# A change to a kernel

A Trainium2 kernel in Tile for eight cores. Each change is traced through the code before it is run; then its result is given, and at the end why.

## The inputs

From the reference program:

~~~python
kernel_name = 'mk_adaln_ffn_d1_seqx_r4_2280d0'
~~~

The reference program's inputs, by name, type and shape, before any split over the cores:

~~~text
x: bfloat16 [64, 64, 512]
cond_2048: bfloat16 [64, 512]
L0_cond_coupling: bfloat16 [512, 512]
L0_cond_bias: bfloat16 [512]
L0_ffn_gate_w: bfloat16 [8, 512]
L0_ffn_gate_bias: bfloat16 [8]
L0_ffn_shared_gw: bfloat16 [1408, 512]
L0_ffn_shared_dw: bfloat16 [512, 704]
L0_ffn_up_w: bfloat16 [8, 704, 512]
L0_ffn_down_w: bfloat16 [8, 512, 352]
~~~

## The kernel

This version passes the check below.

~~~python
import concourse.bass as bass
from concourse import mybir
from concourse.masks import make_identity
F32 = mybir.dt.float32
BF = mybir.dt.bfloat16
U32 = mybir.dt.uint32
AF = mybir.ActivationFunctionType
OP = mybir.AluOpType
DT, EPS, ALPHA, BETA, CL = 0.01, 0.08, 0.7, 0.8, 20.0
T = 64
GROUPS = [16, 16, 16, 12, 4]
ALL = [list(range(8))]
def input_shard_spec():
    c = ("core_a", "core_b", "hbm")
    return {"x": (c, None, None), "cond_2048": (c, None)}
def kernel(tc, ins, outs):
    nc = tc.nc
    V, S, G, PE = nc.vector, nc.scalar, nc.gpsimd, nc.tensor
    x, cond, out = ins["x"], ins["cond_2048"], outs[0]
    H = DT
    cs = [H / 2, H / 2, H, H / 6]
    a1, a2 = H / 2 * EPS, H * EPS
    with tc.sbuf_pool(name="const", bufs=1) as cp, tc.sbuf_pool(name="wk", bufs=3) as wk, \
         tc.sbuf_pool(name="fw", bufs=3) as fw, tc.sbuf_pool(name="grp", bufs=2) as gp, \
         tc.psum_pool(name="ps", bufs=1) as pp, tc.psum_pool(name="gu", bufs=2) as pgu, \
         tc.psum_pool(name="acc", bufs=1) as pacc, tc.psum_pool(name="misc", bufs=2) as pm:
        CT = cp.tile([128, 4, 512], BF, name="CT")
        nc.sync.dma_start_transpose(out=CT[:], in_=ins["L0_cond_coupling"][:, :])
        XT = cp.tile([128, 4, 512], BF, name="XT")
        nc.sync.dma_start_transpose(out=XT[:], in_=x[:, :, :].rearrange("b t n -> (b t) n"))
        cb = cp.tile([8, 512], BF, name="cb")
        nc.scalar.dma_start(out=cb[:], in_=cond[:, :])
        bb = cp.tile([4, 128], BF, name="bb")
        nc.scalar.dma_start(out=bb[:], in_=ins["L0_cond_bias"].rearrange("(a b) -> a b", b=128))
        gwb = cp.tile([8, 512], BF, name="gwb")
        nc.scalar.dma_start(out=gwb[:], in_=ins["L0_ffn_gate_w"][:, :])
        gbias = cp.tile([128, 8], BF, name="gbias")
        nc.gpsimd.dma_start(out=gbias[:], in_=ins["L0_ffn_gate_bias"].rearrange("(o e) -> o e", o=1).to_broadcast([128, 8]))
        SGT = cp.tile([128, 4, 1408], BF, name="SGT")
        nc.sync.dma_start_transpose(out=SGT[:], in_=ins["L0_ffn_shared_gw"][:, :])
        UPT = [cp.tile([128, 4, 704], BF, name=f"UPT{e}") for e in range(8)]
        DNT = [cp.tile([128, 3, 512], BF, name=f"DNT{e}") for e in range(8)]
        for e in range(8):
            nc.sync.dma_start_transpose(out=UPT[e][:], in_=ins["L0_ffn_up_w"][e, :, :])
            for j in range(3):
                w = 128 if j < 2 else 96
                if j < 2:
                    nc.sync.dma_start_transpose(out=DNT[e][:, j:j + 1, :], in_=ins["L0_ffn_down_w"][e, :, j * 128:j * 128 + 128])
        SDT = cp.tile([128, 6, 512], BF, name="SDT")
        for j in range(5):
            nc.sync.dma_start_transpose(out=SDT[:, j:j + 1, :], in_=ins["L0_ffn_shared_dw"][:, j * 128:j * 128 + 128])
        identf = cp.tile([128, 128], F32, name="identf")
        make_identity(nc, identf[:])
        identb = cp.tile([128, 128], BF, name="identb")
        V.tensor_copy(identb[:], identf[:])
        rag = cp.tile([128, 8, 4, 96], BF, name="rag")
        for e in range(8):
            nc.scalar.dma_start(out=rag[:, e, :, :], in_=ins["L0_ffn_down_w"][e, :, 256:352].rearrange("(a p) h -> p a h", p=128))
        rags = cp.tile([128, 4, 64], BF, name="rags")
        nc.scalar.dma_start(out=rags[:], in_=ins["L0_ffn_shared_dw"][:, 640:704].rearrange("(a p) h -> p a h", p=128))
        cbf = cp.tile([8, 512], F32, name="cbf")
        V.tensor_copy(cbf[:], cb[:])
        bbf = cp.tile([4, 128], F32, name="bbf")
        V.tensor_copy(bbf[:], bb[:])
        gwf = cp.tile([8, 512], F32, name="gwf")
        V.tensor_copy(gwf[:], gwb[:])
        gbf = cp.tile([128, 8], F32, name="gbf")
        V.tensor_copy(gbf[:], gbias[:])
        ps0 = pm.tile([128, 512], F32, name="mps")
        for k in range(4):
            PE.transpose(ps0[:, k * 8:k * 8 + 8], cbf[:, k * 128:(k + 1) * 128], identf[:8, :8])
        q = cp.tile([128, 4, 8], F32, name="q0")
        V.tensor_copy(q[:], ps0[:, 0:32].rearrange("p (a b) -> p a b", a=4))
        ps1 = pm.tile([128, 512], F32, name="mps")
        PE.transpose(ps1[:, 0:4], bbf[:, :], identf[:4, :4])
        biasT = cp.tile([128, 4], F32, name="biasT")
        V.tensor_copy(biasT[:], ps1[:, 0:4])
        ps2 = pm.tile([128, 512], F32, name="mps")
        for k in range(4):
            PE.transpose(ps2[:, k * 8:k * 8 + 8], gwf[:, k * 128:(k + 1) * 128], identf[:8, :8])
        GWT = cp.tile([128, 4, 8], F32, name="GWT")
        V.tensor_copy(GWT[:], ps2[:, 0:32].rearrange("p (a b) -> p a b", a=4))
        DR = cp.tile([128, T, 4, 8], F32, name="DR")
        for k in range(4):
            G.tensor_scalar(DR[:, :, k, :].rearrange("p t b -> p b t"), XT[:, k, :].rearrange("p (b t) -> p b t", t=T), biasT[:, k:k + 1], None, OP.add)
        iota8i = cp.tile([128, 8], mybir.dt.int32, name="iota8i")
        G.iota(iota8i[:], pattern=[[1, 8]], base=0, channel_multiplier=0)
        iota8 = cp.tile([128, 8], F32, name="iota8")
        V.tensor_copy(iota8[:], iota8i[:])
        for e in range(8):
            psr = pm.tile([128, 512], BF, name="mps")
            for a in range(4):
                PE.transpose(psr[:96, a * 128:(a + 1) * 128], rag[:, e, a, :], identb[:])
            nc.any.tensor_copy(DNT[e][:96, 2, :], psr[:96, :])
        psr = pm.tile([128, 512], BF, name="mps")
        for a in range(4):
            PE.transpose(psr[:64, a * 128:(a + 1) * 128], rags[:, a, :], identb[:])
        nc.any.tensor_copy(SDT[:64, 5, :], psr[:64, :])
        p = q
        QF = None
        def sh(name, dt=F32, pool=wk):
            return pool.tile([128, 4, 8], dt, name=name)
        def stt(o, i0, sc, i1, op0=OP.mult, op1=OP.add):
            V.scalar_tensor_tensor(o[:], i0[:], sc, i1[:], op0, op1)
        def pool_axpy(dst, a, sc, b):
            t_ = sh("ptmp")
            G.tensor_scalar(t_[:], a[:], sc, None, OP.mult)
            G.tensor_tensor(dst[:], t_[:], b[:], OP.add)
        def step(t, q, p, qdst):
            d = DR[:, t, :, :]
            g = sh("g")
            G.tensor_tensor(g[:], d, p[:], OP.subtract)
            D1 = sh("D1")
            pool_axpy(D1, g, H / 2, q)
            w = sh("w")
            wt = sh("wt")
            G.tensor_scalar(wt[:], p[:], -BETA, ALPHA, OP.mult, OP.add)
            G.tensor_tensor(w[:], wt[:], q[:], OP.add)
            ps_ = [p]
            qs = [q]
            Ds = [D1]
            for s in range(4):
                qc = qs[s]
                th = sh("th", BF)
                S.activation(th[:], qc[:], AF.Tanh)
                ic = [pp.tile([128, n, 8], F32, name=f"ic{i}") for i, n in enumerate((1, 1, 2))]
                ch = [(0, 1), (1, 2), (2, 4)]
                for i, (lo, hi) in enumerate(ch):
                    for m in range(lo, hi):
                        for k in range(4):
                            PE.matmul(ic[i][:, m - lo, :], CT[:, k, m * 128:(m + 1) * 128], th[:, k, :], start=(k == 0), stop=(k == 3))
                u = sh("u")
                stt(u, qc, -1.0 / 3, qc, OP.mult, OP.mult)
                v = sh("v")
                stt(v, u, 1.0, qc, OP.add, OP.mult)
                A = sh("A")
                if s < 3:
                    stt(A, v, cs[s], Ds[s])
                else:
                    stt(A, v, cs[s], E)
                qn = sh("qn")
                for i, (lo, hi) in enumerate(ch):
                    V.scalar_tensor_tensor(qn[:, lo:hi, :], ic[i][:], cs[s], A[:, lo:hi, :], OP.mult, OP.add)
                if s < 3:
                    pn = sh(f"p{s + 2}")
                    pool_axpy(pn, w, a1 if s < 2 else a2, p)
                    gg = sh("gg")
                    G.tensor_tensor(gg[:], d, pn[:], OP.subtract)
                    ps_.append(pn)
                    if s < 2:
                        D = sh("D")
                        pool_axpy(D, gg, cs[s + 1], q)
                        Ds.append(D)
                    else:
                        e1 = sh("e1")
                        pool_axpy(e1, qs[2], 2.0, qs[1])
                        e2 = sh("e2")
                        G.tensor_tensor(e2[:], e1[:], q[:], OP.subtract)
                        e3 = sh("e3")
                        G.tensor_tensor(e3[:], e2[:], qn[:], OP.add)
                        e4 = sh("e4")
                        G.tensor_scalar(e4[:], gg[:], H / 6, None, OP.mult)
                        E = sh("E")
                        pool_axpy(E, e3, 1.0 / 3, e4)
                    w = sh("w")
                    wt = sh("wt")
                    G.tensor_scalar(wt[:], pn[:], -BETA, ALPHA, OP.mult, OP.add)
                    G.tensor_tensor(w[:], wt[:], qn[:], OP.add)
                qs.append(qn)
            f1 = sh("f1")
            pool_axpy(f1, ps_[2], 2.0, ps_[1])
            f2 = sh("f2")
            G.tensor_tensor(f2[:], f1[:], ps_[3][:], OP.add)
            f3 = sh("f3")
            G.tensor_tensor(f3[:], f2[:], p[:], OP.subtract)
            f4 = sh("f4")
            G.tensor_scalar(f4[:], w[:], H / 6 * EPS, None, OP.mult)
            f5 = sh("f5")
            pool_axpy(f5, f3, 1.0 / 3, f4)
            pnext = sh("pnext")
            G.tensor_scalar(pnext[:], f5[:], CL, -CL, OP.min, OP.max)
            V.tensor_scalar(qdst[:], qs[4][:], CL, -CL, OP.min, OP.max)
            return pnext
        every_out = out[:, :, :].rearrange("(r b) t n -> t b r n", b=8)
        xtok = x[:, :, :].rearrange("b t n -> t b n")
        def ffn(t0, ts, QF):
            n = ts * 8
            xn = gp.tile([128, 512], BF, name="xn")
            for i in range(ts):
                nc.scalar.dma_start(out=xn[i * 8:i * 8 + 8, :], in_=x[:, t0 + i, :])
            QB = gp.tile([128, 4, 128], BF, name="QB")
            G.tensor_copy(QB[:, :, :n], QF[:, :, :n])
            lg = pm.tile([128, 512], F32, name="mps")
            for k in range(4):
                PE.matmul(lg[:n, 0:8], QF[:, k, :n], GWT[:, k, :], start=(k == 0), stop=(k == 3))
            ex = gp.tile([128, 8], F32, name="ex")
            S.activation(ex[:n], lg[:n, 0:8], AF.Exp, scale=-1.0)
            ex1 = gp.tile([128, 8], F32, name="ex1")
            V.tensor_scalar(ex1[:n], ex[:n], 1.0, None, OP.add)
            sc = gp.tile([128, 8], F32, name="sc")
            V.reciprocal(sc[:n], ex1[:n])
            sb = gp.tile([128, 8], F32, name="sb")
            V.tensor_tensor(sb[:n], sc[:n], gbf[:n], OP.add)
            mx = gp.tile([128, 8], F32, name="mx")
            V.max(mx[:n], sb[:n])
            mi = gp.tile([128, 8], U32, name="mi")
            V.max_index(mi[:n], mx[:n], sb[:n])
            mif = gp.tile([128, 2], F32, name="mif")
            V.tensor_copy(mif[:n], mi[:n, 0:2])
            o1 = gp.tile([128, 8], F32, name="o1")
            V.scalar_tensor_tensor(o1[:n], iota8[:n], mif[:n, 0:1], sc[:n], OP.is_equal, OP.mult)
            o2 = gp.tile([128, 8], F32, name="o2")
            V.scalar_tensor_tensor(o2[:n], iota8[:n], mif[:n, 1:2], sc[:n], OP.is_equal, OP.mult)
            wsum = gp.tile([128, 1], F32, name="wsum")
            ws = gp.tile([128, 8], F32, name="ws")
            V.tensor_tensor(ws[:n], o1[:n], o2[:n], OP.add)
            V.reduce_sum(wsum[:n], ws[:n], axis=mybir.AxisListType.X)
            wr = gp.tile([128, 1], F32, name="wr")
            V.reciprocal(wr[:n], wsum[:n])
            we = gp.tile([128, 8], BF, name="we")
            V.tensor_scalar(we[:n], ws[:n], wr[:n, 0:1], None, OP.mult)
            WE = gp.tile([128, 8, 128], BF, name="WE")
            for hf in range(2):
                wps = pm.tile([128, 512], F32, name="mps")
                for e in range(4):
                    ee = hf * 4 + e
                    PE.matmul(wps[:, e * 128:e * 128 + n], we[:n, ee:ee + 1].to_broadcast([n, 128]), identb[:n, :n], start=True, stop=True)
                S.activation(WE[:, hf * 4:hf * 4 + 4, :n], wps[:].rearrange("p (a b) -> p a b", a=4)[:, :, :n], AF.Copy)
            acc = pacc.tile([128, 512], F32, name="acc")
            jobs = []
            for j in range(6):
                w = 128 if j < 5 else 64
                jobs.append((SGT, 704 + j * 128, j * 128, w, SDT[:w, j, :], None))
            for e in range(8):
                for j in range(3):
                    w = 128 if j < 2 else 96
                    jobs.append((UPT[e], j * 128, 352 + j * 128, w, DNT[e][:w, j, :], e))
            for i, (W, go, uo, w, dn, e) in enumerate(jobs):
                gu = pgu.tile([128, 2, 128], F32, name="gu")
                for hf, o in ((0, go), (1, uo)):
                    for k in range(4):
                        PE.matmul(gu[:w, hf, :n], W[:, k, o:o + w], QB[:, k, :n], start=(k == 0), stop=(k == 3))
                tg = fw.tile([128, 128], F32, name="tg")
                S.activation(tg[:w, :n], gu[:w, 0, :n], AF.Tanh, scale=0.5)
                z = fw.tile([128, 128], F32, name="z")
                V.scalar_tensor_tensor(z[:w, :n], tg[:w, :n], 1.0, gu[:w, 0, :n], OP.add, OP.mult)
                h = fw.tile([128, 128], BF, name="h")
                V.scalar_tensor_tensor(h[:w, :n], z[:w, :n], 0.5, gu[:w, 1, :n], OP.mult, OP.mult)
                if e is not None:
                    h2 = fw.tile([128, 128], BF, name="h2")
                    G.tensor_tensor(h2[:w, :n], h[:w, :n], WE[:w, e, :n], OP.mult)
                    h = h2
                PE.matmul(acc[:n, :], h[:w, :n], dn, start=(i == 0), stop=(i == len(jobs) - 1))
            res = gp.tile([128, 512], BF, name="res")
            V.tensor_tensor(res[:n], acc[:n], xn[:n], OP.add)
            every = gp.tile([128, 8, 512], BF, name="every")
            with tc.collective(replica_groups=ALL, shared_outs=[every[:n]], sems=1) as cc:
                (recv,) = cc.sems
                inc = cc.remote_dma_broadcast_einops(every[:n], res[:n], remote_sem=recv, repeat="R p f -> S p R f")
                cc.wait_inc(recv, inc, acquire=[every[:n]])
            for i in range(ts):
                nc.sync.dma_start(out=every_out[t0 + i], in_=every[i * 8:i * 8 + 8, :, :])
        t0 = 0
        pend = None
        for ts in GROUPS:
            QF = gp.tile([128, 4, 128], F32, name="QF", bufs=3)
            for t in range(t0, t0 + ts):
                qdst = QF[:, :, (t - t0) * 8:(t - t0) * 8 + 8]
                p = step(t, q, p, qdst)
                q = qdst
            if pend:
                ffn(*pend)
            pend = (t0, ts, QF)
            t0 += ts
        ffn(*pend)
~~~

## The check

Each version is built for the chip and then run in the instruction-level simulator with its race detector on. The run must end, and the outputs must be finite and agree with the reference within bounds. A version can fail by a data race, a semaphore race, a deadlock, NaN or inf, wrong values, a read of memory that it has not written, or a refusal by the build. The simulator fills memory that was never written with NaN and refuses most reads of bytes that still belong to an earlier tile. Tile gives a tile its slot at its first write; tiles of one tag take their slots in the order in which the code first writes them, while other ready work may be reordered; a deadlock over slots is found when the kernel is built.

## Change 1, to the kernel above

~~~diff
--- before.py
+++ after.py
@@ -1,3 +1,4 @@
+import numpy as np
 import concourse.bass as bass
 from concourse import mybir
 from concourse.masks import make_identity
@@ -6,24 +7,60 @@
 U32 = mybir.dt.uint32
 AF = mybir.ActivationFunctionType
 OP = mybir.AluOpType
-DT, EPS, ALPHA, BETA, CL = 0.01, 0.08, 0.7, 0.8, 20.0
+ET = mybir.EngineType
+H, EPS, ALPHA, BETA, CL = 0.01, 0.08, 0.7, 0.8, 20.0
+SHIFT = ALPHA / BETA
 T = 64
 GROUPS = [16, 16, 16, 12, 4]
 ALL = [list(range(8))]
+CS = [H / 2, H / 2, H, H / 6]
+def linear_forms():
+    e = np.eye(6)
+    d, p, q, q2, q3, q4 = e
+    a1, a2 = H / 2 * EPS, H * EPS
+    p2 = p + a1 * (q - BETA * p)
+    p3 = p + a1 * (q2 - BETA * p2)
+    p4 = p + a2 * (q3 - BETA * p3)
+    g1 = H / 2 * (d - p)
+    d2 = q + H / 2 * (d - p2)
+    d3 = q + H * (d - p3)
+    en = (q2 + 2 * q3 - q) / 3 + H / 6 * (d - p4)
+    pn = (p2 + 2 * p3 + p4 - p) / 3 + a2 / 6 * (q4 - BETA * p4)
+    return np.stack([g1, d2, d3, en, pn])
+LF = linear_forms()
+KU = [-c / 3 for c in CS]
+KV = [CS[0] + 1.0, CS[1], CS[2], CS[3] + 1.0 / 3]
 def input_shard_spec():
     c = ("core_a", "core_b", "hbm")
     return {"x": (c, None, None), "cond_2048": (c, None)}
+class Tasks:
+    def __init__(self):
+        self.q = {"pe": [], "act": [], "dve": [], "pool": []}
+        self.now = 0
+    def add(self, eng, cost, fn, deps=()):
+        t = {"cost": cost, "fn": fn, "deps": list(deps), "at": None}
+        self.q[eng].append(t)
+        return t
+    def run(self, eng, budget):
+        Q = self.q[eng]
+        while Q and Q[0]["cost"] <= budget and all(d["at"] is not None and d["at"] < self.now for d in Q[0]["deps"]):
+            t = Q.pop(0)
+            t["fn"]()
+            t["at"] = self.now
+            budget -= t["cost"]
+    def flush(self):
+        while any(self.q.values()):
+            self.now += 1
+            for e in ("pe", "act", "dve", "pool"):
+                self.run(e, 2000)
 def kernel(tc, ins, outs):
     nc = tc.nc
     V, S, G, PE = nc.vector, nc.scalar, nc.gpsimd, nc.tensor
     x, cond, out = ins["x"], ins["cond_2048"], outs[0]
-    H = DT
-    cs = [H / 2, H / 2, H, H / 6]
-    a1, a2 = H / 2 * EPS, H * EPS
     with tc.sbuf_pool(name="const", bufs=1) as cp, tc.sbuf_pool(name="wk", bufs=3) as wk, \
-         tc.sbuf_pool(name="fw", bufs=3) as fw, tc.sbuf_pool(name="grp", bufs=2) as gp, \
-         tc.psum_pool(name="ps", bufs=1) as pp, tc.psum_pool(name="gu", bufs=2) as pgu, \
-         tc.psum_pool(name="acc", bufs=1) as pacc, tc.psum_pool(name="misc", bufs=2) as pm:
+         tc.sbuf_pool(name="fw", bufs=4) as fw, tc.sbuf_pool(name="grp", bufs=2) as gp, \
+         tc.psum_pool(name="ps", bufs=1) as pp, tc.psum_pool(name="gu", bufs=3) as pgu, \
+         tc.psum_pool(name="acc", bufs=1) as pacc, tc.psum_pool(name="misc", bufs=1) as pm:
         CT = cp.tile([128, 4, 512], BF, name="CT")
         nc.sync.dma_start_transpose(out=CT[:], in_=ins["L0_cond_coupling"][:, :])
         XT = cp.tile([128, 4, 512], BF, name="XT")
@@ -38,17 +75,15 @@
         nc.gpsimd.dma_start(out=gbias[:], in_=ins["L0_ffn_gate_bias"].rearrange("(o e) -> o e", o=1).to_broadcast([128, 8]))
         SGT = cp.tile([128, 4, 1408], BF, name="SGT")
         nc.sync.dma_start_transpose(out=SGT[:], in_=ins["L0_ffn_shared_gw"][:, :])
+        SDT = cp.tile([128, 6, 512], BF, name="SDT")
+        for j in range(5):
+            nc.sync.dma_start_transpose(out=SDT[:, j:j + 1, :], in_=ins["L0_ffn_shared_dw"][:, j * 128:j * 128 + 128])
         UPT = [cp.tile([128, 4, 704], BF, name=f"UPT{e}") for e in range(8)]
         DNT = [cp.tile([128, 3, 512], BF, name=f"DNT{e}") for e in range(8)]
         for e in range(8):
             nc.sync.dma_start_transpose(out=UPT[e][:], in_=ins["L0_ffn_up_w"][e, :, :])
-            for j in range(3):
-                w = 128 if j < 2 else 96
-                if j < 2:
-                    nc.sync.dma_start_transpose(out=DNT[e][:, j:j + 1, :], in_=ins["L0_ffn_down_w"][e, :, j * 128:j * 128 + 128])
-        SDT = cp.tile([128, 6, 512], BF, name="SDT")
-        for j in range(5):
-            nc.sync.dma_start_transpose(out=SDT[:, j:j + 1, :], in_=ins["L0_ffn_shared_dw"][:, j * 128:j * 128 + 128])
+            for j in range(2):
+                nc.sync.dma_start_transpose(out=DNT[e][:, j:j + 1, :], in_=ins["L0_ffn_down_w"][e, :, j * 128:j * 128 + 128])
         identf = cp.tile([128, 128], F32, name="identf")
         make_identity(nc, identf[:])
         identb = cp.tile([128, 128], BF, name="identb")
@@ -66,167 +101,123 @@
         V.tensor_copy(gwf[:], gwb[:])
         gbf = cp.tile([128, 8], F32, name="gbf")
         V.tensor_copy(gbf[:], gbias[:])
-        ps0 = pm.tile([128, 512], F32, name="mps")
+        mps = pm.tile([128, 512], F32, name="mps")
         for k in range(4):
-            PE.transpose(ps0[:, k * 8:k * 8 + 8], cbf[:, k * 128:(k + 1) * 128], identf[:8, :8])
-        q = cp.tile([128, 4, 8], F32, name="q0")
-        V.tensor_copy(q[:], ps0[:, 0:32].rearrange("p (a b) -> p a b", a=4))
-        ps1 = pm.tile([128, 512], F32, name="mps")
-        PE.transpose(ps1[:, 0:4], bbf[:, :], identf[:4, :4])
-        biasT = cp.tile([128, 4], F32, name="biasT")
-        V.tensor_copy(biasT[:], ps1[:, 0:4])
-        ps2 = pm.tile([128, 512], F32, name="mps")
+            PE.transpose(mps[:, k * 8:k * 8 + 8], cbf[:, k * 128:(k + 1) * 128], identf[:8, :8])
+        PE.transpose(mps[:, 32:36], bbf[:, :], identf[:4, :4])
         for k in range(4):
-            PE.transpose(ps2[:, k * 8:k * 8 + 8], gwf[:, k * 128:(k + 1) * 128], identf[:8, :8])
+            PE.transpose(mps[:, 64 + k * 8:72 + k * 8], gwf[:, k * 128:(k + 1) * 128], identf[:8, :8])
+        qraw0 = cp.tile([128, 4, 8], F32, name="qraw0")
+        V.tensor_copy(qraw0[:], mps[:, 0:32].rearrange("p (a b) -> p a b", a=4))
+        p0 = cp.tile([128, 32], F32, name="p0")
+        V.tensor_scalar(p0[:], mps[:, 0:32], -SHIFT, None, OP.add)
+        biasS = cp.tile([128, 4], F32, name="biasS")
+        V.tensor_scalar(biasS[:], mps[:, 32:36], -SHIFT, None, OP.add)
         GWT = cp.tile([128, 4, 8], F32, name="GWT")
-        V.tensor_copy(GWT[:], ps2[:, 0:32].rearrange("p (a b) -> p a b", a=4))
-        DR = cp.tile([128, T, 4, 8], F32, name="DR")
-        for k in range(4):
-            G.tensor_scalar(DR[:, :, k, :].rearrange("p t b -> p b t"), XT[:, k, :].rearrange("p (b t) -> p b t", t=T), biasT[:, k:k + 1], None, OP.add)
+        V.tensor_copy(GWT[:], mps[:, 64:96].rearrange("p (a b) -> p a b", a=4))
+        Q3 = [cp.tile([128, 4, 8, 4], F32, name=f"Q3_{i}") for i in range(6)]
+        for t_ in Q3:
+            V.memset(t_[:], 0.0)
+        DL = [cp.tile([128, 5, 32, 4], F32, name=f"DL{i}") for i in range(2)]
+        for t_ in DL:
+            G.memset(t_[:], 0.0)
+            for s in range(4):
+                G.memset(t_[:, s, :, 0:1], KU[s])
+                G.memset(t_[:, s, :, 2:3], KV[s])
+        CO = {}
+        for nm, col in (("p", 1), ("q", 2), ("q2", 3), ("q3", 4)):
+            CO[nm] = cp.tile([128, 5, 32], F32, name=f"co_{nm}")
+            for s in range(5):
+                V.memset(CO[nm][:, s, :], float(LF[s, col]))
+        DD = cp.tile([128, T, 5, 32], F32, name="DD")
+        G.memset(DD[:, :, 4, :], 0.0)
+        for s in range(4):
+            for k in range(4):
+                eng = (V, G)[k % 2]
+                eng.tensor_scalar(DD[:, :, s, k * 8:k * 8 + 8].rearrange("p t b -> p b t"), XT[:, k, :].rearrange("p (b t) -> p b t", t=T),
+                                  biasS[:, k:k + 1], float(LF[s, 0]), OP.add, OP.mult)
         iota8i = cp.tile([128, 8], mybir.dt.int32, name="iota8i")
         G.iota(iota8i[:], pattern=[[1, 8]], base=0, channel_multiplier=0)
         iota8 = cp.tile([128, 8], F32, name="iota8")
         V.tensor_copy(iota8[:], iota8i[:])
-        for e in range(8):
-            psr = pm.tile([128, 512], BF, name="mps")
-            for a in range(4):
-                PE.transpose(psr[:96, a * 128:(a + 1) * 128], rag[:, e, a, :], identb[:])
-            nc.any.tensor_copy(DNT[e][:96, 2, :], psr[:96, :])
-        psr = pm.tile([128, 512], BF, name="mps")
-        for a in range(4):
-            PE.transpose(psr[:64, a * 128:(a + 1) * 128], rags[:, a, :], identb[:])
-        nc.any.tensor_copy(SDT[:64, 5, :], psr[:64, :])
-        p = q
-        QF = None
-        def sh(name, dt=F32, pool=wk):
-            return pool.tile([128, 4, 8], dt, name=name)
-        def stt(o, i0, sc, i1, op0=OP.mult, op1=OP.add):
-            V.scalar_tensor_tensor(o[:], i0[:], sc, i1[:], op0, op1)
-        def pool_axpy(dst, a, sc, b):
-            t_ = sh("ptmp")
-            G.tensor_scalar(t_[:], a[:], sc, None, OP.mult)
-            G.tensor_tensor(dst[:], t_[:], b[:], OP.add)
-        def step(t, q, p, qdst):
-            d = DR[:, t, :, :]
-            g = sh("g")
-            G.tensor_tensor(g[:], d, p[:], OP.subtract)
-            D1 = sh("D1")
-            pool_axpy(D1, g, H / 2, q)
-            w = sh("w")
-            wt = sh("wt")
-            G.tensor_scalar(wt[:], p[:], -BETA, ALPHA, OP.mult, OP.add)
-            G.tensor_tensor(w[:], wt[:], q[:], OP.add)
-            ps_ = [p]
-            qs = [q]
-            Ds = [D1]
-            for s in range(4):
-                qc = qs[s]
-                th = sh("th", BF)
-                S.activation(th[:], qc[:], AF.Tanh)
-                ic = [pp.tile([128, n, 8], F32, name=f"ic{i}") for i, n in enumerate((1, 1, 2))]
-                ch = [(0, 1), (1, 2), (2, 4)]
-                for i, (lo, hi) in enumerate(ch):
-                    for m in range(lo, hi):
-                        for k in range(4):
-                            PE.matmul(ic[i][:, m - lo, :], CT[:, k, m * 128:(m + 1) * 128], th[:, k, :], start=(k == 0), stop=(k == 3))
-                u = sh("u")
-                stt(u, qc, -1.0 / 3, qc, OP.mult, OP.mult)
-                v = sh("v")
-                stt(v, u, 1.0, qc, OP.add, OP.mult)
-                A = sh("A")
-                if s < 3:
-                    stt(A, v, cs[s], Ds[s])
-                else:
-                    stt(A, v, cs[s], E)
-                qn = sh("qn")
-                for i, (lo, hi) in enumerate(ch):
-                    V.scalar_tensor_tensor(qn[:, lo:hi, :], ic[i][:], cs[s], A[:, lo:hi, :], OP.mult, OP.add)
-                if s < 3:
-                    pn = sh(f"p{s + 2}")
-                    pool_axpy(pn, w, a1 if s < 2 else a2, p)
-                    gg = sh("gg")
-                    G.tensor_tensor(gg[:], d, pn[:], OP.subtract)
-                    ps_.append(pn)
-                    if s < 2:
-                        D = sh("D")
-                        pool_axpy(D, gg, cs[s + 1], q)
-                        Ds.append(D)
-                    else:
-                        e1 = sh("e1")
-                        pool_axpy(e1, qs[2], 2.0, qs[1])
-                        e2 = sh("e2")
-                        G.tensor_tensor(e2[:], e1[:], q[:], OP.subtract)
-                        e3 = sh("e3")
-                        G.tensor_tensor(e3[:], e2[:], qn[:], OP.add)
-                        e4 = sh("e4")
-                        G.tensor_scalar(e4[:], gg[:], H / 6, None, OP.mult)
-                        E = sh("E")
-                        pool_axpy(E, e3, 1.0 / 3, e4)
-                    w = sh("w")
-                    wt = sh("wt")
-                    G.tensor_scalar(wt[:], pn[:], -BETA, ALPHA, OP.mult, OP.add)
-                    G.tensor_tensor(w[:], wt[:], qn[:], OP.add)
-                qs.append(qn)
-            f1 = sh("f1")
-            pool_axpy(f1, ps_[2], 2.0, ps_[1])
-            f2 = sh("f2")
-            G.tensor_tensor(f2[:], f1[:], ps_[3][:], OP.add)
-            f3 = sh("f3")
-            G.tensor_tensor(f3[:], f2[:], p[:], OP.subtract)
-            f4 = sh("f4")
-            G.tensor_scalar(f4[:], w[:], H / 6 * EPS, None, OP.mult)
-            f5 = sh("f5")
-            pool_axpy(f5, f3, 1.0 / 3, f4)
-            pnext = sh("pnext")
-            G.tensor_scalar(pnext[:], f5[:], CL, -CL, OP.min, OP.max)
-            V.tensor_scalar(qdst[:], qs[4][:], CL, -CL, OP.min, OP.max)
-            return pnext
         every_out = out[:, :, :].rearrange("(r b) t n -> t b r n", b=8)
-        xtok = x[:, :, :].rearrange("b t n -> t b n")
+        TK = Tasks()
+        def weight_tasks():
+            for e in range(9):
+                psr = {}
+                w = 96 if e < 8 else 64
+                def tr(e=e, psr=psr, w=w):
+                    psr["t"] = pm.tile([128, 512], BF, name="mps")
+                    for a in range(4):
+                        src = rag[:, e, a, :] if e < 8 else rags[:, a, :]
+                        PE.transpose(psr["t"][:w, a * 128:(a + 1) * 128], src, identb[:])
+                def ev(lo, e=e, psr=psr, w=w):
+                    dst = DNT[e][:w, 2, lo:lo + 256] if e < 8 else SDT[:w, 5, lo:lo + 256]
+                    S.activation(dst, psr["t"][:w, lo:lo + 256], AF.Copy)
+                a_ = TK.add("pe", 250, tr, [prev_ev] if e else [])
+                TK.add("act", 310, lambda f=ev: f(0), [a_])
+                prev_ev = TK.add("act", 310, lambda f=ev: f(256), [a_])
+            return prev_ev
         def ffn(t0, ts, QF):
             n = ts * 8
+            L = {}
             xn = gp.tile([128, 512], BF, name="xn")
             for i in range(ts):
-                nc.scalar.dma_start(out=xn[i * 8:i * 8 + 8, :], in_=x[:, t0 + i, :])
+                nc.sync.dma_start(out=xn[i * 8:i * 8 + 8, :], in_=x[:, t0 + i, :])
             QB = gp.tile([128, 4, 128], BF, name="QB")
-            G.tensor_copy(QB[:, :, :n], QF[:, :, :n])
-            lg = pm.tile([128, 512], F32, name="mps")
-            for k in range(4):
-                PE.matmul(lg[:n, 0:8], QF[:, k, :n], GWT[:, k, :], start=(k == 0), stop=(k == 3))
-            ex = gp.tile([128, 8], F32, name="ex")
-            S.activation(ex[:n], lg[:n, 0:8], AF.Exp, scale=-1.0)
-            ex1 = gp.tile([128, 8], F32, name="ex1")
-            V.tensor_scalar(ex1[:n], ex[:n], 1.0, None, OP.add)
-            sc = gp.tile([128, 8], F32, name="sc")
-            V.reciprocal(sc[:n], ex1[:n])
-            sb = gp.tile([128, 8], F32, name="sb")
-            V.tensor_tensor(sb[:n], sc[:n], gbf[:n], OP.add)
-            mx = gp.tile([128, 8], F32, name="mx")
-            V.max(mx[:n], sb[:n])
-            mi = gp.tile([128, 8], U32, name="mi")
-            V.max_index(mi[:n], mx[:n], sb[:n])
-            mif = gp.tile([128, 2], F32, name="mif")
-            V.tensor_copy(mif[:n], mi[:n, 0:2])
-            o1 = gp.tile([128, 8], F32, name="o1")
-            V.scalar_tensor_tensor(o1[:n], iota8[:n], mif[:n, 0:1], sc[:n], OP.is_equal, OP.mult)
-            o2 = gp.tile([128, 8], F32, name="o2")
-            V.scalar_tensor_tensor(o2[:n], iota8[:n], mif[:n, 1:2], sc[:n], OP.is_equal, OP.mult)
-            wsum = gp.tile([128, 1], F32, name="wsum")
-            ws = gp.tile([128, 8], F32, name="ws")
-            V.tensor_tensor(ws[:n], o1[:n], o2[:n], OP.add)
-            V.reduce_sum(wsum[:n], ws[:n], axis=mybir.AxisListType.X)
-            wr = gp.tile([128, 1], F32, name="wr")
-            V.reciprocal(wr[:n], wsum[:n])
-            we = gp.tile([128, 8], BF, name="we")
-            V.tensor_scalar(we[:n], ws[:n], wr[:n, 0:1], None, OP.mult)
-            WE = gp.tile([128, 8, 128], BF, name="WE")
+            for c in range(2):
+                tqb = TK.add("act", 310, lambda c=c: S.activation(QB[:, 2 * c:2 * c + 2, :n], QF[:, 2 * c:2 * c + 2, :n], AF.Copy))
+            def tl(nm, shape, dt=F32):
+                L[nm] = gp.tile(shape, dt, name=nm)
+                return L[nm]
+            def gate():
+                L["lg"] = pm.tile([128, 512], F32, name="mps")
+                for k in range(4):
+                    PE.matmul(L["lg"][:n, 0:8], QF[:, k, :n], GWT[:, k, :], start=(k == 0), stop=(k == 3))
+            def gact():
+                S.activation(tl("lt", [128, 8])[:n], L["lg"][:n, 0:8], AF.Tanh, scale=0.5)
+                S.activation(tl("ls", [128, 8])[:n], L["lg"][:n, 0:8], AF.Silu)
+            steps = [
+                lambda: V.tensor_scalar(tl("lm", [128, 8])[:n], L["lg"][:n, 0:8], -1.0, None, OP.min),
+                lambda: V.tensor_scalar(tl("mk", [128, 8])[:n], L["lg"][:n, 0:8], -1.0, None, OP.is_lt),
+                lambda: V.reciprocal(tl("lr", [128, 8])[:n], L["lm"][:n]),
+                lambda: V.tensor_scalar(tl("s1", [128, 8])[:n], L["lt"][:n], 0.5, 0.5, OP.mult, OP.add),
+                lambda: V.tensor_tensor(tl("s2", [128, 8])[:n], L["ls"][:n], L["lr"][:n], OP.mult),
+                lambda: V.tensor_tensor(tl("s3", [128, 8])[:n], L["s2"][:n], L["s1"][:n], OP.subtract),
+                lambda: V.tensor_tensor(tl("s4", [128, 8])[:n], L["s3"][:n], L["mk"][:n], OP.mult),
+                lambda: V.tensor_tensor(tl("sc", [128, 8])[:n], L["s4"][:n], L["s1"][:n], OP.add),
+                lambda: V.tensor_tensor(tl("sb", [128, 8])[:n], L["sc"][:n], gbf[:n], OP.add),
+                lambda: V.max(tl("mx", [128, 8])[:n], L["sb"][:n]),
+                lambda: V.max_index(tl("mi", [128, 8], U32)[:n], L["mx"][:n], L["sb"][:n]),
+                lambda: V.tensor_copy(tl("mif", [128, 2])[:n], L["mi"][:n, 0:2]),
+                lambda: V.scalar_tensor_tensor(tl("o1", [128, 8])[:n], iota8[:n], L["mif"][:n, 0:1], L["sc"][:n], OP.is_equal, OP.mult),
+                lambda: V.scalar_tensor_tensor(tl("o2", [128, 8])[:n], iota8[:n], L["mif"][:n, 1:2], L["sc"][:n], OP.is_equal, OP.mult),
+                lambda: V.tensor_tensor(tl("ws", [128, 8])[:n], L["o1"][:n], L["o2"][:n], OP.add),
+                lambda: V.reduce_sum(tl("wsum", [128, 1])[:n], L["ws"][:n], axis=mybir.AxisListType.X),
+                lambda: V.reciprocal(tl("wr", [128, 1])[:n], L["wsum"][:n]),
+                lambda: V.tensor_scalar(tl("we", [128, 8], BF)[:n], L["ws"][:n], L["wr"][:n, 0:1], None, OP.mult),
+            ]
+            tg0 = TK.add("pe", 400, gate, [tqb] + ([self_prev["misc"]] if self_prev["misc"] else []))
+            tga = TK.add("act", 220, gact, [tg0])
+            prev = tga
+            for f in steps:
+                prev = TK.add("dve", 80, f, [prev] if prev is tga else [tga])
+            tl("WE", [128, 8, 128], BF)
+            tcp = prev
             for hf in range(2):
-                wps = pm.tile([128, 512], F32, name="mps")
-                for e in range(4):
-                    ee = hf * 4 + e
-                    PE.matmul(wps[:, e * 128:e * 128 + n], we[:n, ee:ee + 1].to_broadcast([n, 128]), identb[:n, :n], start=True, stop=True)
-                S.activation(WE[:, hf * 4:hf * 4 + 4, :n], wps[:].rearrange("p (a b) -> p a b", a=4)[:, :, :n], AF.Copy)
-            acc = pacc.tile([128, 512], F32, name="acc")
+                def wmm(hf=hf):
+                    L["wps"] = pm.tile([128, 512], F32, name="mps")
+                    for e in range(4):
+                        ee = hf * 4 + e
+                        PE.matmul(L["wps"][:, e * 128:e * 128 + n], L["we"][:n, ee:ee + 1].to_broadcast([n, 128]), identb[:n, :n], start=True, stop=True)
+                tm_ = TK.add("pe", 220, wmm, [tcp])
+                for e2 in range(2):
+                    def wcp(hf=hf, e2=e2):
+                        S.activation(L["WE"][:, hf * 4 + e2 * 2:hf * 4 + e2 * 2 + 2, :n],
+                                     L["wps"][:].rearrange("p (a b) -> p a b", a=4)[:, e2 * 2:e2 * 2 + 2, :n], AF.Copy)
+                    tcp = TK.add("act", 310, wcp, [tm_])
+            self_prev["misc"] = tcp
+            tWE = tcp
             jobs = []
             for j in range(6):
                 w = 128 if j < 5 else 64
@@ -235,41 +226,175 @@
                 for j in range(3):
                     w = 128 if j < 2 else 96
                     jobs.append((UPT[e], j * 128, 352 + j * 128, w, DNT[e][:w, j, :], e))
+            nj = len(jobs)
+            st = [dict() for _ in jobs]
+            dn_t = []
+            def down_task(i, W, w, dn, e):
+                def down():
+                    if i == 0:
+                        L["acc"] = pacc.tile([128, 512], F32, name="acc")
+                    PE.matmul(L["acc"][:n, :], st[i]["h"][:w, :n], dn, start=(i == 0), stop=(i == nj - 1))
+                deps = [st[i]["th"]]
+                if i == 0 and self_prev["acc"]:
+                    deps.append(self_prev["acc"])
+                st[i]["td"] = TK.add("pe", 220, down, deps)
+            LAG = 3
             for i, (W, go, uo, w, dn, e) in enumerate(jobs):
-                gu = pgu.tile([128, 2, 128], F32, name="gu")
-                for hf, o in ((0, go), (1, uo)):
+                d0 = [tqb]
+                hist = self_prev["h"]
+                if len(hist) >= 3:
+                    d0.append(hist[-3])
+                def mmg(i=i, W=W, o=go, w=w):
+                    st[i]["gu"] = pgu.tile([128, 2, 128], F32, name="gu")
                     for k in range(4):
-                        PE.matmul(gu[:w, hf, :n], W[:, k, o:o + w], QB[:, k, :n], start=(k == 0), stop=(k == 3))
-                tg = fw.tile([128, 128], F32, name="tg")
-                S.activation(tg[:w, :n], gu[:w, 0, :n], AF.Tanh, scale=0.5)
-                z = fw.tile([128, 128], F32, name="z")
-                V.scalar_tensor_tensor(z[:w, :n], tg[:w, :n], 1.0, gu[:w, 0, :n], OP.add, OP.mult)
-                h = fw.tile([128, 128], BF, name="h")
-                V.scalar_tensor_tensor(h[:w, :n], z[:w, :n], 0.5, gu[:w, 1, :n], OP.mult, OP.mult)
+                        PE.matmul(st[i]["gu"][:w, 0, :n], W[:, k, o:o + w], QB[:, k, :n], start=(k == 0), stop=(k == 3))
+                def mmu(i=i, W=W, o=uo, w=w):
+                    for k in range(4):
+                        PE.matmul(st[i]["gu"][:w, 1, :n], W[:, k, o:o + w], QB[:, k, :n], start=(k == 0), stop=(k == 3))
+                t1 = TK.add("pe", 215, mmg, d0)
+                t2 = TK.add("pe", 215, mmu, d0)
+                def act(i=i, w=w):
+                    st[i]["sg"] = fw.tile([128, 128], BF, name="sg")
+                    S.activation(st[i]["sg"][:w, :n], st[i]["gu"][:w, 0, :n], AF.Silu)
+                t3 = TK.add("act", 200, act, [t1, t2])
+                half = [(0, n)] if n <= 64 else [(0, 64), (64, n)]
+                def hmul(lo, hi, i=i, w=w):
+                    if lo == 0:
+                        st[i]["h"] = fw.tile([128, 128], BF, name="h")
+                    V.tensor_tensor(st[i]["h"][:w, lo:hi], st[i]["sg"][:w, lo:hi], st[i]["gu"][:w, 1, lo:hi], OP.mult)
+                for lo, hi in half:
+                    t4 = TK.add("dve", 127, lambda lo=lo, hi=hi, f=hmul: f(lo, hi), [t3])
+                self_prev["h"].append(t4)
+                st[i]["th"] = t4
                 if e is not None:
-                    h2 = fw.tile([128, 128], BF, name="h2")
-                    G.tensor_tensor(h2[:w, :n], h[:w, :n], WE[:w, e, :n], OP.mult)
-                    h = h2
-                PE.matmul(acc[:n, :], h[:w, :n], dn, start=(i == 0), stop=(i == len(jobs) - 1))
-            res = gp.tile([128, 512], BF, name="res")
-            V.tensor_tensor(res[:n], acc[:n], xn[:n], OP.add)
-            every = gp.tile([128, 8, 512], BF, name="every")
-            with tc.collective(replica_groups=ALL, shared_outs=[every[:n]], sems=1) as cc:
-                (recv,) = cc.sems
-                inc = cc.remote_dma_broadcast_einops(every[:n], res[:n], remote_sem=recv, repeat="R p f -> S p R f")
-                cc.wait_inc(recv, inc, acquire=[every[:n]])
-            for i in range(ts):
-                nc.sync.dma_start(out=every_out[t0 + i], in_=every[i * 8:i * 8 + 8, :, :])
-        t0 = 0
-        pend = None
-        for ts in GROUPS:
-            QF = gp.tile([128, 4, 128], F32, name="QF", bufs=3)
-            for t in range(t0, t0 + ts):
-                qdst = QF[:, :, (t - t0) * 8:(t - t0) * 8 + 8]
-                p = step(t, q, p, qdst)
-                q = qdst
-            if pend:
-                ffn(*pend)
-            pend = (t0, ts, QF)
-            t0 += ts
-        ffn(*pend)
+                    def wmul(i=i, w=w, e=e):
+                        h2 = fw.tile([128, 128], BF, name="h2")
+                        V.tensor_tensor(h2[:w, :n], st[i]["h"][:w, :n], L["WE"][:w, e, :n], OP.mult)
+                        st[i]["h"] = h2
+                    st[i]["th"] = TK.add("dve", 127, wmul, [t4, tWE])
+                if i >= LAG:
+                    down_task(i - LAG, *[jobs[i - LAG][a] for a in (0, 3, 4, 5)])
+            for i in range(nj - LAG, nj):
+                down_task(i, *[jobs[i][a] for a in (0, 3, 4, 5)])
+            last = st[nj - 1]["td"]
+            res = tl("res", [128, 512], BF)
+            for c in range(4):
+                lastd = TK.add("dve", 200, lambda c=c: V.tensor_tensor(res[:n, c * 128:(c + 1) * 128], L["acc"][:n, c * 128:(c + 1) * 128], xn[:n, c * 128:(c + 1) * 128], OP.add), [last])
+            self_prev["acc"] = lastd
+            def send():
+                every = gp.tile([128, 8, 512], BF, name="every")
+                with tc.collective(replica_groups=ALL, shared_outs=[every[:n]], sems=1) as cc:
+                    (recv,) = cc.sems
+                    inc = cc.remote_dma_broadcast_einops(every[:n], res[:n], remote_sem=recv, repeat="R p f -> S p R f")
+                    cc.wait_inc(recv, inc, acquire=[every[:n]])
+                for i in range(ts):
+                    nc.sync.dma_start(out=every_out[t0 + i], in_=every[i * 8:i * 8 + 8, :, :])
+            TK.add("pool", 300, send, [lastd])
+        self_prev = {"misc": None, "acc": None, "h": []}
+        CH = [(0, 1), (1, 2), (2, 4)]
+        with tc.manual_schedule(engines={ET.PE, ET.Activation, ET.DVE, ET.Pool}):
+            self_prev["misc"] = weight_tasks()
+            q3 = Q3[0]
+            for c in range(3):
+                V.tensor_copy(q3[:, :, :, c + 1], qraw0[:])
+            qi = 1
+            par = 0
+            D = DL[0]
+            def begin_p(D, t, p):
+                gg = wk.tile([128, 32], F32, name="gg")
+                G.tensor_scalar(gg[:], p[:], float(LF[0, 1]), None, OP.mult)
+                G.tensor_tensor(D[:, 0, :, 3], gg[:], DD[:, t, 0, :], OP.add)
+                Mp = wk.tile([128, 5, 32], F32, name="Mp")
+                G.tensor_tensor(Mp[:, 1:5, :], p[:].unsqueeze(1).to_broadcast([128, 4, 32]), CO["p"][:, 1:5, :], OP.mult)
+                G.tensor_tensor(D[:, 1:5, :, 3], Mp[:, 1:5, :], DD[:, t, 1:5, :], OP.add)
+            def accum(D, nm, lo, qq):
+                M = wk.tile([128, 5, 32], F32, name="Mq")
+                qv = qq[:, :, :, 1].rearrange("p a b -> p (a b)").unsqueeze(1).to_broadcast([128, 5 - lo, 32])
+                G.tensor_tensor(M[:, lo:5, :], qv, CO[nm][:, lo:5, :], OP.mult)
+                G.tensor_tensor(D[:, lo:5, :, 3], D[:, lo:5, :, 3], M[:, lo:5, :], OP.add)
+            begin_p(D, 0, p0)
+            thsrc = qraw0
+            t0 = 0
+            first = True
+            for ts in GROUPS:
+                QF = gp.tile([128, 4, 128], F32, name="QF", bufs=3)
+                for t in range(t0, t0 + ts):
+                    for s in range(4):
+                        TK.now += 1
+                        th = []
+                        for lo, hi in CH:
+                            th_ = wk.tile([128, hi - lo, 8], BF, name=f"th{lo}")
+                            src = thsrc[:, lo:hi, :] if s == 0 else q3[:, lo:hi, :, 1]
+                            S.activation(th_[:], src, AF.Tanh)
+                            th += [th_[:, i, :] for i in range(hi - lo)]
+                        if s == 0 and t > 0:
+                            S.activation(QFp[:, :, qcol:qcol + 8], q3[:, :, :, 1], AF.Copy)
+                        TK.run("act", 420)
+                        As = wk.tile([128, 4, 8, 4], F32, name="As")
+                        Af, qf, df = (a.rearrange("p a b c -> p (a b c)") for a in (As[:], q3[:], q3[:]))
+                        dfl = D[:, s, :, :].rearrange("p a b -> p (a b)")
+                        if s == 0:
+                            V.tensor_tensor_scan(Af[:, 0:64], qf[:, 0:64], dfl[:, 0:64], 0.0, OP.mult, OP.add)
+                            V.tensor_tensor_scan(Af[:, 64:128], qf[:, 64:128], dfl[:, 64:128], 0.0, OP.mult, OP.add)
+                        else:
+                            V.tensor_tensor_scan(Af[:], qf[:], dfl[:], 0.0, OP.mult, OP.add)
+                        if s == 3:
+                            pacc_ = wk.tile([128, 32], F32, name="pac")
+                            V.scalar_tensor_tensor(pacc_[:], q3[:, :, :, 1].rearrange("p a b -> p (a b)"), float(LF[4, 5]), D[:, 4, :, 3], OP.mult, OP.add)
+                        TK.run("dve", 170)
+                        if s < 3:
+                            accum(D, ("q", "q2", "q3")[s], s + 1, q3)
+                        else:
+                            pn = wk.tile([128, 32], F32, name="pn")
+                            G.tensor_scalar(pn[:], pacc_[:], CL - SHIFT, -CL - SHIFT, OP.min, OP.max)
+                            if t + 1 < T:
+                                Dn = DL[(t + 1) % 2]
+                                begin_p(Dn, t + 1, pn)
+                        TK.run("pool", 300)
+                        ic = [pp.tile([128, hi - lo, 8], F32, name=f"ic{lo}") for lo, hi in CH]
+                        def dst(m):
+                            return ic[m][:, 0, :] if m < 2 else ic[2][:, m - 2, :]
+                        def mm(m, k):
+                            PE.matmul(dst(m), CT[:, k, m * 128:(m + 1) * 128], th[k], start=(k == 0 and m != 3), stop=(k == 3), skip_group_check=True)
+                        for k in range(2):
+                            for m in range(4):
+                                mm(m, k)
+                        for m in range(4):
+                            for k in (2, 3):
+                                mm(m, k)
+                        TK.run("pe", 440)
+                        if s < 3:
+                            qn = Q3[qi % 6]
+                            qi += 1
+                            for i, (lo, hi) in enumerate(CH):
+                                w = (hi - lo) * 8
+                                V.scalar_tensor_tensor(qn[:, lo:hi, :, 1:4].rearrange("p a b c -> p (a b) c"),
+                                                       ic[i][:].rearrange("p a b -> p (a b)").unsqueeze(2).to_broadcast([128, w, 3]), CS[s],
+                                                       As[:, lo:hi, :, 3].rearrange("p a b -> p (a b)").unsqueeze(2).to_broadcast([128, w, 3]), OP.mult, OP.add)
+                            q3 = qn
+                        else:
+                            qraw = wk.tile([128, 4, 8], F32, name="qraw")
+                            for i, (lo, hi) in enumerate(CH):
+                                V.scalar_tensor_tensor(qraw[:, lo:hi, :], ic[i][:], CS[s], As[:, lo:hi, :, 3], OP.mult, OP.add)
+                            qn = Q3[qi % 6]
+                            qi += 1
+                            for lo, hi in ((0, 2), (2, 4)):
+                                V.tensor_scalar(qn[:, lo:hi, :, 1:4].rearrange("p a b c -> p (a b) c"),
+                                                qraw[:, lo:hi, :].rearrange("p a b -> p (a b)").unsqueeze(2).to_broadcast([128, 16, 3]), CL, -CL, OP.min, OP.max)
+                            q3 = qn
+                            thsrc = qraw
+                            QFp, qcol = QF, (t - t0) * 8
+                            if t + 1 < T:
+                                D = Dn
+                        TK.run("dve", 130)
+                if t == T - 1:
+                    S.activation(QFp[:, :, qcol:qcol + 8], q3[:, :, :, 1], AF.Copy)
+                TK.now += 1
+                print("TASKS", t0, {k: (len(v), sum(a["cost"] for a in v)) for k, v in TK.q.items()}, flush=True)
+                pend = (t0, ts, QF)
+                t0 += ts
+                if t == T - 1:
+                    ffn(*pend)
+                else:
+                    ffn(*pend)
+            TK.flush()
~~~

### Trace

1. The diff, in order.
 - Imports and constants: `linear_forms()`, `LF`, `KU`, `KV`, `SHIFT`. A new `Tasks` class with four queues.
 - Pools: `fw` 3→4, `gu` 2→3, `misc` 2→1.
 - `SDT` loads move earlier. Setup transposes share one `mps` tile.
 - New const tiles `qraw0`, `p0`, `biasS`, `Q3` (6), `DL` (2), `CO` (4) and `DD`; `DR` goes.
 - Ragged weight transposes become tasks (`mps`, `DNT[e][:,2]`, `SDT[:,5]`).
 - `ffn` becomes queued tasks (`xn`, `QB`, `WE`, `gu`, `sg`, `h`, `h2`, `acc`, `res`, `every`).
 - The solver is rewritten with a scan, inside `tc.manual_schedule` on four engines.

2. PSUM: three `ic` tags ×1, `gu` ×3, `acc` 1, `mps` 1. That is 8 banks, and the Trainium skill gives 8 per partition. It fits exactly.

3. SBUF, bytes per partition.
 - const: CT and XT 8192; small loads 2320; SGT 11264; UPT 45056; DNT 24576; SDT 6144; identities 768; rag and rags 6656; fp32 copies 4640; `qraw0`/`p0`/`biasS`/`GWT` 400; Q3 3072; DL 5120; CO 2560; DD 64·160·4 = 40960; iota 64. Sum 161792.
 - grp: 2·(1024+1024+2048+1024+8192) = 26624, QF 6144, twenty small tags at 32·2 = 1280. Sum 34048.
 - fw: 4·768 = 3072. wk: 3·2400 = 7200.
 - Total 206112 against about 208 KiB. It fits with about 6,700 to spare; padding of the few sub-32-byte tiles does not change that.

4. Algebra of the scan. `q3` holds (0,q,q,q) and `D[:, s]` holds (KU,0,KV,Dv) per element. The state goes KU, KU·q, KU·q²+KV, then KU·q³+KV·q+Dv. With KU=-c/3 this is c·(q−q³/3) plus Dv plus the excess in KV. At s=0 the excess 1 supplies the q of D1; at s=3 the excess 1/3 supplies qn/3 of the old `E`, which `en` omits. Column 0 resets the state, so the split at 64 is harmless. The shift α/β turns ALPHA−βp+q into q−βp', and d−p is unchanged because `biasS` carries the same shift. In `pn` the weights (1+2+1−1)/3 = 1 preserve the shift; the clip uses `CL - SHIFT`. It agrees.

5. Are the rows of D complete when scanned? `begin_p` writes rows 0–4 of column 3. `accum` adds q to rows 1–4 at s=0, q2 to rows 2–4 at s=1, q3 to rows 3–4 at s=2. Row s needs only earlier stages. Row 4 takes q4 through `float(LF[4, 5])` at s=3. `begin_p(Dn, ...)` writes the other buffer, and `D = Dn` follows. Columns 0–2 come from the memsets. `DD` row 4 is zero, and `pn` has no d term. Closed.

6. `Q3` column 0 is only ever the memset zero; each `qn` write covers `1:4`. At t=0 columns 1–3 come from `qraw0`. Tanh takes the unclipped `qraw`, while the scan takes the clipped value; tanh beyond 20 is saturated, so the values agree.

7. Does `start=(k == 0 and m != 3)` lose m=3? m=2 and m=3 share the `ic2` bank. Order at k=0: m=2 starts, clearing the bank's bits and setting its eight columns; m=3 then finds clear bits and overwrites. The Trainium skill lists exactly this idiom, on disjoint columns. Later k accumulate. The previous `ic2` has been read by the DVE in the preceding stage. Correct.

8. `gu`: half 0 finishes its four matmuls before half 1's start clears the bits; data stay. `act` waits on both t1 and t2. Reuse of slot i−3 waits for `hist[-3]`, job i−3's last `hmul`, already emitted. Closed.

9. `mps` with one slot: each `tr` waits for `prev_ev`; `gate` for the last `wcp` or last weight evacuation; the first `wmm` for the last DVE step, after the reads of `lg`; the second `wmm` for the last copy of the first half. No new first write is emitted ahead of an old read.

10. `h`/`h2`, four slots: job i+4's `mmg` stands behind `down(i)` in the PE queue because LAG is 3. `sg` of i+4 comes after `hmul(i+1)`. `acc` waits for `lastd`. Late-bound lambdas carry their indices as defaults, and `L`, `n`, `res` belong to one call.

11. Budgets. `res` tasks cost 200, but DVE runs get 170 and 130. `Q[0]["cost"] <= budget` is never true, so the DVE queue stops at group 0's `res` until `flush` with 2000. Does this lock a slot?
 - `QF` has three slots. The fourth is first written at t=49 and needs group 0's QB copies and gate, emitted in group 1.
 - The fifth is first written at t=61 and needs group 1's QB copies and `gate`. Those sit behind group 0's ffn work, which does not wait on `res`: about 93 PE tasks at up to two per stage and 84 DVE tasks of 127 at up to two per stage fit in group 1 and the start of group 2. `gate` precedes the blocked `wmm`. So they are emitted in time.

12. `xn` has two slots and its DMAs are emitted at the `ffn` call. The third waits for group 0's `res` adds, emitted later in `flush`. Is there a cycle? These DMAs are on SP, which is outside the manual engines. Even if SP kept code order, the outputs stand behind the fifth `xn`, which waits for group 2's `res`. That needs send 0 to free its `res` slot, and not any output DMA. `every`'s third tile waits for output 0, after that. No engine waits back on SP in a circle.

13. Does `flush` end? Every cost is below 2000 and each dependence points to a task earlier in its pipeline; the head tasks of the four queues unblock in turn PE, ACT, DVE, Pool. Sends 0–4 come in the same order on all cores.

14. QF's last column: at a group end the copy is emitted in the next step's s=0 before `TK.run("act", 420)`, so QB reads it after. At t=63 the explicit copy precedes `ffn`. Weight slices: all `ev` tasks precede QB in the ACT queue, so `down` reads written `DNT`.

15. Operands: Pool reads SBUF only; each DVE op has at most one PSUM input, and all start on partition 0. Gate: for lg<−1, silu/lg, else 0.5+0.5·tanh(lg/2), both sigmoid; the divisor is at most −1. FFN Silu equals the old form, with `sg` rounded once to bf16.

16. No fault was found. The riskiest access is the fifth QF's first write under the stalled DVE queue, closed by `gate` standing ahead of `wmm` in the PE queue. The residual risks are the third `xn`, whose wait on later-emitted adds closes no circle, the small SBUF margin, and a routing flip from rounding. The forecast is a pass, though a slow one.

Verdict before the run: it passes the check (chance of passing: 75 in 100).

### Result

The version passed the check.

## Why change 1 passed

A near version deadlocked:

~~~text
concourse.bass_interp.DeadlockException: Deadlock detected!
Tile xn_7270 (needed by I-7271, InstDMACopy from kernel.py::165) is waiting for a slot of tag 'xn' (without tag= or offset=, a tile's tag is its name) of pool 'grp' (bufs=2); all of that tag's slots are held by xn_2620, xn_4945.
Tile QF_7290 (needed by I-7441, InstActivation from kernel.py::329) is waiting for a slot of tag 'QF' (without tag= or offset=, a tile's tag is its name) of pool 'grp' (bufs=3); all of that tag's slots are held by QF_2640, QF_311, QF_4965.
If the tiles on a line above must be live at the same time, raise bufs= for their tag or give some of them another tag.
[cut]
~~~

From that version to this one:

~~~diff
--- before.py
+++ after.py
@@ -152,9 +152,10 @@
                         src = rag[:, e, a, :] if e < 8 else rags[:, a, :]
                         PE.transpose(psr["t"][:w, a * 128:(a + 1) * 128], src, identb[:])
-                def ev(e=e, psr=psr, w=w):
-                    dst = DNT[e][:w, 2, :] if e < 8 else SDT[:w, 5, :]
-                    S.activation(dst, psr["t"][:w, :], AF.Copy)
+                def ev(lo, e=e, psr=psr, w=w):
+                    dst = DNT[e][:w, 2, lo:lo + 256] if e < 8 else SDT[:w, 5, lo:lo + 256]
+                    S.activation(dst, psr["t"][:w, lo:lo + 256], AF.Copy)
                 a_ = TK.add("pe", 250, tr, [prev_ev] if e else [])
-                prev_ev = TK.add("act", 560, ev, [a_])
+                TK.add("act", 310, lambda f=ev: f(0), [a_])
+                prev_ev = TK.add("act", 310, lambda f=ev: f(256), [a_])
             return prev_ev
         def ffn(t0, ts, QF):
@@ -165,5 +166,6 @@
                 nc.sync.dma_start(out=xn[i * 8:i * 8 + 8, :], in_=x[:, t0 + i, :])
             QB = gp.tile([128, 4, 128], BF, name="QB")
-            tqb = TK.add("act", 500, lambda: S.activation(QB[:, :, :n], QF[:, :, :n], AF.Copy))
+            for c in range(2):
+                tqb = TK.add("act", 310, lambda c=c: S.activation(QB[:, 2 * c:2 * c + 2, :n], QF[:, 2 * c:2 * c + 2, :n], AF.Copy))
             def tl(nm, shape, dt=F32):
                 L[nm] = gp.tile(shape, dt, name=nm)
@@ -389,4 +391,5 @@
                     S.activation(QFp[:, :, qcol:qcol + 8], q3[:, :, :, 1], AF.Copy)
                 TK.now += 1
+                print("TASKS", t0, {k: (len(v), sum(a["cost"] for a in v)) for k, v in TK.q.items()}, flush=True)
                 pend = (t0, ts, QF)
                 t0 += ts
~~~

The easiest place to break was the ACT task queue. `run` stops at a head whose cost exceeds the budget, and the steps offer only `TK.run("act", 420)`.

In the near version, `TK.add("act", 560, ev, [a_])` is the first ACT task, so nothing behind it could be emitted before `TK.flush()`. The QB copy at 500 would also have stuck. QB is the reader that helps release QF, so three QF tiles stayed held. At t=49 the solver's ACT copy needs the fourth. That matches `QF_7290` needed by an `InstActivation`, with all three slots held. The QB copies come later in ACT's manual order, which closes a likely circle. The `xn` line is likely a consequence, since the `res` adds that release it are also left to `flush`.

Here each half costs 310, which is at most 420. QB and `gate` of group 0 are emitted in group 1, and those of group 1 in group 2. Five groups need only two reused QF slots, at t=49 and t=61, so the later DVE stall on `res` at 200 against 170 and 130 does no harm. The rule comes from `run` in the code; the message confirms the slot wait.

On a chip. No chip run of this version is shown, and a pass in the simulator leaves that open.

The trace in hindsight. The forecast was right. Step 11 decided it: it found the QF reuse under a stalled queue, at t=49 and t=61. Recounting confirms 93 PE tasks, 84 DVE tasks of 127, the 206112 bytes of step 3 and the eight banks of step 2. The gap is in step 11, which tested the PE and DVE costs but never set the ACT costs of 310 against 420. That was the margin the near version lacked, so its claim that the QB copies are emitted in time lacked that support. The pass settles step 12's doubt about the third `xn` at build, as well as the space margin and the rounding doubt of step 16.

To carry over. When tasks are emitted by budget between hand-ordered instructions, compare each queue's largest task cost with the budget of its own engine, and check that whatever releases a reused slot is emitted before that slot's next first write on the same engine.
